# A change to a kernel

A Trainium2 kernel in Tile. Each change is traced through the code before it is run; then its result is given, and at the end why.

## The inputs

From the reference program:

~~~python
kernel_name = 'mk_adj_preln_d2_adj_512_d2737d'
def setup_inputs(seed: int = 0):
    np.random.seed(seed)
    _w = jnp.asarray
    def _rec_inputs():
        import jax
        import jax.numpy as jnp
        _gk = jax.random.key(seed)
        x = 7.22e-05 + 1 * jax.random.normal(jax.random.fold_in(_gk, 1), (64, 256, 512), jnp.float32)
        _a = jax.random.bernoulli(jax.random.fold_in(_gk, 2), 0.03125, (256, 256))
        _af = _a.astype(jnp.float32)
        adj = _af
        return x, adj
    x, adj = _rec_inputs()
    def _L0_gnn_setup():
        import jax, jax.numpy as jnp
        import numpy as np
        B, N, D = (8, 2048, 512)
        key = jax.random.key(seed)
        k1, k2, k3, k4, k5 = jax.random.split(key, 5)
        neuron_states = jax.random.normal(k1, (B, N, D), dtype=jnp.float32)
        adjacency = jax.random.randint(k2, (N, N), 0, 2).astype(jnp.float32)
        scale = 1.0 / np.sqrt(D)
        Wq = jax.random.normal(k3, (D, D), dtype=jnp.float32) * scale
        Wk = jax.random.normal(k4, (D, D), dtype=jnp.float32) * scale
        Wv = jax.random.normal(k5, (D, D), dtype=jnp.float32) * scale
        return {'neuron_states': neuron_states, 'adjacency': adjacency, 'Wq': Wq, 'Wk': Wk, 'Wv': Wv}
    _L0_gnn_all = _L0_gnn_setup()
    _L0_gnn_in = {k: v for k, v in _L0_gnn_all.items() if k in ('Wq', 'Wk', 'Wv', )}
    del _L0_gnn_all
    def _L1_gnn_setup():
        import jax, jax.numpy as jnp
        import numpy as np
        B, N, D, O = (8, 4096, 512, 512)
        key = jax.random.key(seed)
        k1, k2, k3, k4 = jax.random.split(key, 4)
        x = jax.random.normal(k1, (B, N, D), dtype=jnp.float32)
        adj = jax.random.uniform(k2, (N, N), dtype=jnp.float32)
        weight = jax.random.normal(k3, (D, O), dtype=jnp.float32) * 0.02
        bias = jax.random.normal(k4, (O,), dtype=jnp.float32) * 0.02
        return {'x': x, 'adj': adj, 'weight': weight, 'bias': bias}
    _L1_gnn_all = _L1_gnn_setup()
    _L1_gnn_in = {k: v for k, v in _L1_gnn_all.items() if k in ('weight', 'bias', )}
    del _L1_gnn_all
    return {
        "x": x,
        "adj": adj,
        "L0_gnn_Wq": _L0_gnn_in["Wq"],
        "L0_gnn_Wk": _L0_gnn_in["Wk"],
        "L0_gnn_Wv": _L0_gnn_in["Wv"],
        "L1_gnn_weight": _L1_gnn_in["weight"],
        "L1_gnn_bias": _L1_gnn_in["bias"],
    }
~~~

## The kernel

This version passes the check below.

~~~python
from contextlib import ExitStack
import concourse.bass as bass
import concourse.tile as tile
from concourse import mybir
from concourse.bass import ts
from concourse.masks import make_identity
from concourse._compat import with_exitstack
F32 = mybir.dt.float32
F32R = mybir.dt.float32r
I32 = mybir.dt.int32
AF = mybir.ActivationFunctionType
ALU = mybir.AluOpType
EngineType = mybir.EngineType
EPS = 1e-5
@with_exitstack
def kernel_body(
    ctx: ExitStack,
    tc: tile.TileContext,
    x: bass.AP,
    adj: bass.AP,
    wq: bass.AP,
    wk: bass.AP,
    wv: bass.AP,
    weight: bass.AP,
    bias: bass.AP,
    out: bass.AP,
):
    nc = tc.nc
    P = 128
    B, N, D = x.shape
    DC = D // P
    NC = N // P
    NB = 2
    TC = NB * NC
    T = NB * N
    NP = B // NB
    HD = D // 2
    HT_ = T // 2
    HC = DC // 2
    S = 32
    xs = x.rearrange("(i b) (c p) d -> i p b c d", b=NB, p=P)
    outs = out.rearrange("(i b) (c p) d -> i p b c d", b=NB, p=P)
    const = ctx.enter_context(tc.tile_pool(name="const", bufs=1))
    twice = ctx.enter_context(tc.tile_pool(name="twice", bufs=2))
    work = ctx.enter_context(tc.tile_pool(name="work", bufs=1))
    whole = ctx.enter_context(tc.tile_pool(name="whole", bufs=2))
    small = ctx.enter_context(tc.tile_pool(name="small", bufs=3))
    ps_m = ctx.enter_context(tc.tile_pool(name="ps_m", bufs=8, space=bass.MemoryType.PSUM))
    X, H, HL, G, V, R, H2, Y = ({} for _ in range(8))
    ring = [const.tile([P, NB, NC, D], F32, name=f"x_ring{n}") for n in range(5)]
    blocks = const.tile([P, TC, DC, P], F32, name="blocks")
    def load(i, queue=nc.sync):
        X[i] = ring[i % len(ring)]
        queue.dma_start(out=X[i], in_=xs[i])
    wq_sb = work.tile([P, DC, D], F32, tag="g", name="wq_sb")
    wk_sb = twice.tile([P, DC, D], F32, tag="v", name="wk_sb")
    wv_sb = work.tile([P, DC, D], F32, tag="h2", name="wv_sb")
    adj_sb = work.tile([P, NC, N], F32, tag="placed", name="adj_sb")
    w_sb = const.tile([P, DC, D], F32, name="w_sb")
    bias_bc = const.tile([P, D], F32, name="bias_bc")
    nc.scalar.dma_start(out=adj_sb, in_=adj.rearrange("(c p) n -> p c n", p=P))
    for e in range(DC):
        nc.sync.dma_start(out=wq_sb[:, e], in_=wq[e * P : (e + 1) * P, :])
        nc.scalar.dma_start(out=wk_sb[:, e], in_=wk[e * P : (e + 1) * P, :])
    load(0)
    ones = const.tile([P, 1], F32, name="ones")
    nc.gpsimd.memset(ones, 1.0)
    warm = const.tile([P, P], F32, name="warm")
    nc.gpsimd.memset(warm, 0.0)
    ident = const.tile([P, P], F32, name="ident")
    make_identity(nc, ident)
    def load_wv():
        nc.scalar.dma_start(out=wv_sb, in_=wv.rearrange("(c p) d -> p c d", p=P))
    def load_w_and_bias():
        nc.scalar.dma_start(out=w_sb, in_=weight.rearrange("(c p) d -> p c d", p=P))
        nc.scalar.dma_start(
            out=bias_bc, in_=bass.AP(tensor=bias.tensor, offset=bias.offset, ap=[[0, P], [1, D]])
        )
    def flat(t):
        return t.rearrange("p b c d -> p (b c) d")
    def right_blocks(w):
        return lambda j, k: w[:, j * HC : (j + 1) * HC, k * HD : (k + 1) * HD]
    def right_operands(b, t):
        sub = nc.vector.tensor_sub
        diff = t[3] if len(t) > 3 else b(0, 1)
        steps = [
            lambda: sub(t[1], b(1, 1), b(0, 1)),
            lambda: sub(diff, b(0, 1), b(0, 0)),
            lambda: sub(t[0], b(1, 1), diff),
            lambda: sub(t[2], b(1, 0), t[0]),
        ]
        return {1: b(0, 0), 2: b(1, 0), 3: b(1, 1), 4: t[2], 5: diff, 6: t[0], 7: t[1]}, steps
    def weight_operands(w, name):
        t = const.tile([P, 3, HC, HD], F32, name=f"{name}_t")
        return right_operands(right_blocks(w), [t[:, n] for n in range(3)])
    def run(steps):
        for step in steps:
            step()
    def left_blocks(at):
        return lambda i, j: at[:, j * HC : (j + 1) * HC, i]
    def left_factors(a, s):
        v = nc.vector
        steps = [
            lambda: v.tensor_sub(s[0], a(0, 0), a(1, 0)),
            lambda: v.tensor_add(a(1, 0), a(1, 0), a(1, 1)),
            lambda: v.tensor_sub(s[1], a(1, 0), a(0, 0)),
            lambda: v.tensor_sub(s[2], a(0, 1), s[1]),
        ]
        return {1: a(0, 0), 2: a(0, 1), 3: s[2], 4: a(1, 1), 5: a(1, 0), 6: s[1], 7: s[0]}, steps
    def left_operands(pool, at, tag, i):
        s = pool.tile([P, 3, HC, HT_], F32, tag=tag, name=f"{tag}_{i}")
        return left_factors(left_blocks(at), [s[:, n] for n in range(3)])
    def winograd_steps(product, take, early=False):
        bank_a = ps_m.tile([P, 512], F32, tag="pm", name="bank_a")
        bank_c = ps_m.tile([P, 512], F32, tag="pm", name="bank_c")
        bank_b = ps_m.tile([P, 512], F32, tag="pm", name="bank_b")
        order = [
            (bank_a, 1, True, 0, 0, True),
            (bank_c, 5, True, 1, 1, True),
            (bank_a, 6, False, 0, 1, True),
            (bank_c, 3, False, 0, 1, False),
            (bank_a, 7, False, 1, 1, False),
            (bank_b, 2, True, 0, 0, False),
            (bank_a, 4, False, 1, 0, True),
        ]
        if early:
            order.insert(1, order.pop(5))
        def step(bank, n, start, i, k, first):
            product(bank, n, start)
            take(i, k, bank, first)
        return [(lambda args=args: step(*args)) for args in order]
    def winograd(product, take, side={}, early=False):
        for at, step in enumerate(winograd_steps(product, take, early)):
            step()
            run(side.get(at, ()))
    def product_tokens_moving(left, right):
        def product(bank, n, start):
            for e in range(HC):
                for d in range(HC):
                    nc.tensor.matmul(
                        bank[:, e * HT_ : (e + 1) * HT_], right[n][:, d, ts(e, P)], left[n][:, d, :],
                        start=(start and e == 0 and d == 0), stop=(d == HC - 1),
                        skip_group_check=True,
                    )
        return product
    def product_weights_moving(left, right):
        def product(bank, n, start):
            for b in range(NB):
                for d in range(HC):
                    nc.tensor.matmul(
                        bank[:, b * HD : (b + 1) * HD], left[n][:, d, ts(b, P)], right[n][:, d, :],
                        start=(start and b == 0 and d == 0), stop=(d == HC - 1),
                        skip_group_check=True,
                    )
        return product
    def product_of_tokens(left, right):
        def product(bank, n, start):
            for b in range(NB):
                for d in range(HC):
                    nc.tensor.matmul(
                        bank[:, ts(b, P)], right[n][:, d, ts(b, P)], left[n][:, d, ts(b, P)],
                        start=(start and b == 0 and d == 0), stop=(d == HC - 1),
                        skip_group_check=True,
                    )
        return product
    def norm(src):
        st = small.tile([P, TC, 6], F32, tag="st", name="st")
        mv = small.tile([P, TC, 2], F32, tag="mv", name="mv")
        rs = small.tile([P, TC], F32, tag="rs", name="rs")
        nb = small.tile([P, TC], F32, tag="nb", name="nb")
        def chunk(c):
            nc.vector.bn_stats(st[:, c, :], src[:, c, :])
            nc.vector.bn_aggr(mv[:, c, :], st[:, c, :])
        def root():
            nc.vector.tensor_scalar(rs, mv[:, :, 1], 0.0, EPS, op0=ALU.max, op1=ALU.add)
            nc.scalar.activation(rs, rs, AF.Sqrt)
        def end():
            nc.vector.reciprocal(rs, rs)
            nc.vector.scalar_tensor_tensor(nb, mv[:, :, 0], -1.0, rs, op0=ALU.mult, op1=ALU.mult)
        def relu(dst, c):
            nc.scalar.activation(
                dst, src[:, c, :], AF.Relu, bias=nb[:, c : c + 1], scale=rs[:, c : c + 1]
            )
        return [(lambda c=c: chunk(c)) for c in range(TC)], root, end, relu
    def norm_by_scalar(src, scratch):
        sm = small.tile([P, TC], F32, tag="sm", name="sm")
        sq = small.tile([P, TC], F32, tag="sq", name="sq")
        rs = small.tile([P, TC], F32, tag="rs", name="rs")
        nb = small.tile([P, TC], F32, tag="nb", name="nb")
        def total(c):
            nc.scalar.activation(scratch[:, c, :], src[:, c, :], AF.Copy, accum_out=sm[:, c : c + 1])
        def mean():
            nc.vector.tensor_single_scalar(sm, sm, -1.0 / D, op=ALU.mult)
        def square(c):
            nc.scalar.activation(
                scratch[:, c, :], src[:, c, :], AF.Square, bias=sm[:, c : c + 1],
                accum_out=sq[:, c : c + 1],
            )
        def root():
            nc.vector.tensor_scalar(sq, sq, 0.0, EPS * D, op0=ALU.max, op1=ALU.add)
            nc.scalar.activation(rs, sq, AF.Sqrt, scale=1.0 / D)
        def end():
            nc.vector.reciprocal(rs, rs)
            nc.vector.tensor_tensor(nb, sm, rs, ALU.mult)
        def relu(c):
            nc.scalar.activation(
                scratch[:, c, :], src[:, c, :], AF.Relu, bias=nb[:, c : c + 1], scale=rs[:, c : c + 1]
            )
        def each(f):
            return [(lambda c=c: f(c)) for c in range(TC)]
        return each(total), mean, each(square), root, end, each(relu)
    def ln0(i):
        if i == 0:
            H[i] = blocks.rearrange("p c d e -> p c (d e)")
        else:
            H[i] = work.tile([P, TC, D], F32, tag="hy", name=f"h_{i}")
        h = H[i]
        chunks, root, end, relu = norm(flat(X[i]))
        return chunks, root, end, [(lambda c=c: relu(h[:, c, :], c)) for c in range(TC)]
    def ln0_by_scalar(i):
        H[i] = work.tile([P, TC, D], F32, tag="hy", name=f"h_{i}")
        return norm_by_scalar(flat(X[i]), H[i])
    def new_ht(i):
        return twice.tile([P, DC, NC, NB * P], F32, tag="ht", name=f"ht_{i}")
    def transposes_by_matmul(i):
        h, ht = H.pop(i), new_ht(i)
        for d in range(DC):
            pt = ps_m.tile([P, T], F32, tag="pm", name="pt")
            for half in range(NC):
                for b in range(NB):
                    nc.tensor.transpose(
                        pt[:, ts(half * NB + b, P)], h[:, b * NC + half, ts(d, P)], ident
                    )
            nc.scalar.copy(ht[:, d].rearrange("p h t -> p (h t)"), pt)
        HL[i], sums = left_operands(twice, ht, "hs", i)
        return sums
    def place_blocks(i):
        h = H.pop(i)
        hv = h.rearrange("p c (d e) -> p c d e", e=P)
        for j in range(P // S):
            for k in range(P // S):
                nc.sync.dma_start(
                    out=blocks[ts(j, S), :, :, ts(k, S)], in_=hv[ts(k, S), :, :, ts(j, S)]
                )
    def transpose_blocks(i):
        ht = new_ht(i)
        by_half = blocks.rearrange("p (b h) d n -> p b h d n", b=NB)
        def step(d, half):
            nc.vector.transpose(
                ht[:, d, half].rearrange("p (b n) -> p b n", b=NB), by_half[:, :, half, d]
            )
        HL[i], sums = left_operands(twice, ht, "hs", i)
        return [(lambda d=d, k=k: step(d, k)) for d in range(DC) for k in range(NC)], sums
    def project_g(i, side={}):
        g = work.tile([P, DC, NC, HT_], F32, tag="g", name=f"g_{i}")
        def take(t, k, bank, first):
            dst = g[:, k * HC : (k + 1) * HC, t, :]
            src = bank.rearrange("p (e t) -> p e t", e=HC)
            if first:
                nc.scalar.copy(dst, src)
            else:
                nc.vector.tensor_add(dst, src, dst)
        winograd(product_tokens_moving(HL[i], m_right), take, side)
        G[i] = g
    def spare_blocks():
        room = blocks.rearrange("p c d e -> p (c d e)")
        return [room[:, ts(n, 512)].rearrange("p (a b) -> p a b", a=2) for n in range(3)]
    def g_operands(i, room=None):
        g = G[i]
        if room is None:
            t = work.tile([P, 3, HC, HT_], F32, tag="ys", name=f"gt_{i}")
            room = [t[:, n] for n in range(3)]
        G[i], steps = right_operands(lambda j, k: g[:, j * HC : (j + 1) * HC, k], room)
        return steps
    def v_products(i):
        V[i] = twice.tile([P, NB, NC, D], F32, tag="v", name=f"v_{i}")
        def take(t, k, bank, first):
            dst = V[i][:, :, t, k * HD : (k + 1) * HD]
            src = bank.rearrange("p (b e) -> p b e", b=NB)
            if first:
                nc.scalar.copy(dst, src)
            else:
                nc.vector.tensor_add(dst, src, dst)
        return product_weights_moving(HL[i], wv_right), take
    def project_v(i, side={}):
        winograd(*v_products(i), side)
    def scores(i, side={}, by_matmul=False):
        left, right = HL.pop(i), G.pop(i)
        rel = work.tile([P, NB, NC, N], F32, tag="rel", name=f"rel_{i}")
        placed = work.tile([P, NB, NC, NC, P], F32, tag="placed", name=f"placed_{i}")
        turned = work.tile([P, NB, NC, NC, P], F32, tag="turned", name=f"turned_{i}")
        rn = small.tile([P, NB, NC], F32, tag="rn", name="rn")
        R[i] = turned, rel
        def take(t, k, bank, first):
            dst = rel[:, :, k, ts(t, P)]
            src = bank[:, :HT_].rearrange("p (b m) -> p b m", b=NB)
            if first:
                nc.scalar.copy(dst, src)
            else:
                nc.vector.tensor_add(dst, src, dst)
        def mask(k):
            nc.vector.tensor_mul(
                rel[:, :, k], rel[:, :, k], adjt_sb[:, k : k + 1, :].to_broadcast([P, NB, N])
            )
        def square_sum(b, k):
            nc.scalar.activation(
                placed[:, b, k].rearrange("p t n -> p (t n)"), rel[:, b, k], AF.Square,
                accum_out=rn[:, b, k : k + 1],
            )
        def root():
            nc.scalar.activation(rn, rn, AF.Sqrt)
        def inverse():
            nc.vector.reciprocal(rn, rn)
        def scale(b, k):
            nc.scalar.activation(rel[:, b, k], rel[:, b, k], AF.Copy, scale=rn[:, b, k : k + 1])
        def place():
            rv = rel.rearrange("p b k (t m) -> p (b k t) m", m=P)
            pv = placed.rearrange("p b k t n -> p (b k t) n")
            for j in range(P // S):
                for k in range(P // S):
                    nc.sync.dma_start(out=pv[ts(j, S), :, ts(k, S)], in_=rv[ts(k, S), :, ts(j, S)])
        def turn(b, k):
            nc.vector.transpose(turned[:, b, :, k], placed[:, b, k])
        def each(f):
            return [(lambda b=b, k=k: f(b, k)) for k in range(NC) for b in range(NB)]
        def turn_at_once():
            for b in range(NB):
                pt = ps_m.tile([P, T], F32, tag="pm", name="pr")
                for t in range(NC):
                    for k in range(NC):
                        nc.tensor.transpose(
                            pt[:, ts(t * NC + k, P)], rel[:, b, k, ts(t, P)], ident
                        )
                nc.scalar.copy(turned[:, b].rearrange("p t k n -> p (t k n)"), pt)
        winograd(product_of_tokens(left, right), take, side)
        if by_matmul:
            masks = [lambda: mask(0), lambda: mask(1)]
            return masks, each(square_sum), root, inverse, rn, turn_at_once
        return (
            [lambda: mask(0), lambda: mask(1)], each(square_sum), root, inverse, each(scale), place,
            each(turn),
        )
    def attend(i, side={}, scale=None):
        rel, v, xt = R.pop(i)[0], flat(V.pop(i)), flat(X[i])
        for b in range(NB):
            for n in range(NC):
                c = b * NC + n
                pm = ps_m.tile([P, 512], F32, tag="pm", name="pu")
                for m in range(NC):
                    nc.tensor.matmul(
                        pm[:, :D], rel[:, b, m, n], v[:, b * NC + m, :],
                        start=(m == 0), stop=(m == NC - 1),
                    )
                if scale is None:
                    nc.vector.tensor_add(xt[:, c, :], pm[:, :D], xt[:, c, :])
                else:
                    nc.vector.scalar_tensor_tensor(
                        xt[:, c, :], pm[:, :D], scale[:, b, n : n + 1], xt[:, c, :],
                        op0=ALU.mult, op1=ALU.add,
                    )
                run(side.get(c, ()))
    def attend_operands(i):
        turned, rel = R.pop(i)
        v, t = V.pop(i), spare_blocks()
        room = rel.rearrange("p b k m -> p (b k m)")
        left, left_steps = left_factors(
            lambda n, m: turned[:, :, m, n],
            [room[:, ts(j, HT_)].rearrange("p (b n) -> p b n", b=NB) for j in range(3)],
        )
        right, right_steps = right_operands(
            lambda m, k: v[:, :, m, ts(k, HD)], t
        )
        R[i] = left, right
        return right_steps, left_steps
    def attend_and_v(i, side):
        xt, (left, right) = X[i], R.pop(i)
        def product(bank, n, start):
            for b in range(NB):
                nc.tensor.matmul(
                    bank[:, ts(b, HD)], left[n][:, b], right[n][:, b],
                    start=(start and b == 0), stop=True, skip_group_check=True,
                )
        def take(t, k, bank, first):
            dst = xt[:, :, t, ts(k, HD)]
            nc.vector.tensor_add(dst, bank.rearrange("p (b e) -> p b e", b=NB), dst)
        both = zip(winograd_steps(product, take), winograd_steps(*v_products(i + 1)))
        for at, (step, v_step) in enumerate(both):
            step()
            v_step()
            run(side.get(at, ()))
    def ln1(i, exact):
        xt = flat(X[i])
        chunks, root, end, relu = norm(xt)
        H2[i] = work.tile([P, 2, TC, D], F32R if exact else F32, tag="h2", name=f"h2_{i}")
        dst, whole_h = H2[i], {}
        if not exact:
            H2[i] = dst[:, 0]
        def relu_bias(c):
            if exact:
                whole_h[c] = whole.tile([P, D], F32, tag="h2c", name="h2c")
            relu(whole_h[c] if exact else dst[:, 0, c, :], c)
            nc.gpsimd.tensor_tensor(xt[:, c, :], xt[:, c, :], bias_bc, ALU.add)
        def upper(c):
            if exact:
                nc.scalar.copy(dst[:, 0, c, :], whole_h[c])
        def lower(c):
            if exact:
                nc.vector.tensor_sub(dst[:, 1, c, :], whole_h[c], dst[:, 0, c, :].bitcast(F32))
        def each(f):
            return [(lambda c=c: f(c)) for c in range(TC)]
        return chunks, root, end, each(relu_bias), each(upper), each(lower)
    def gather(i, exact, side={}):
        h2 = H2.pop(i)
        if exact:
            terms = [(h2[:, s], adjt_r[:, m, :], m) for m in range(NC) for s in range(2)]
        else:
            terms = [(h2, adjt_sb[:, m, :], m) for m in range(NC)]
        y = work.tile([P, DC, NC, NB, P], F32, tag="hy", name=f"yt_{i}")
        for b in range(NB):
            for d0 in range(0, DC, 2):
                pm = ps_m.tile([P, 2, N], F32, tag="pm", name="py")
                for d in range(2):
                    for n, (left, right, m) in enumerate(terms):
                        nc.tensor.matmul(
                            pm[:, d, :], left[:, b * NC + m, ts(d0 + d, P)], right,
                            start=(n == 0), stop=(n == len(terms) - 1),
                        )
                nc.scalar.copy(
                    y[:, d0 : d0 + 2, :, b, :], pm.rearrange("p d (h n) -> p d h n", h=NC)
                )
                run(side.get(b * 2 + d0 // 2, ()))
        Y[i], steps = left_operands(work, y.rearrange("p d h b n -> p d h (b n)"), "ys", i)
        return steps
    def mix(i, side={}, early=False):
        xt = X.pop(i)
        last, taken = i + 1 == NP, set()
        def take(t, k, bank, first):
            block = (slice(None), slice(None), t, slice(k * HD, (k + 1) * HD))
            nc.vector.tensor_add(xt[block], bank.rearrange("p (b e) -> p b e", b=NB), xt[block])
            if last and ((t, k) in taken or (t, k) == (1, 0)):
                nc.sync.dma_start(out=outs[i][block], in_=xt[block])
            taken.add((t, k))
        winograd(product_weights_moving(Y.pop(i), w_right), take, side, early)
        if not last:
            nc.gpsimd.dma_start(out=outs[i], in_=xt)
    def by_slot(*works):
        side = {}
        for work_items in works:
            for n, items in work_items.items():
                side[n] = side.get(n, []) + list(items)
        return side
    def layer_1(parts):
        root, end, relus, uppers, lowers = parts
        return {
            0: [root, end, relus[0], relus[1]],
            1: [uppers[0], uppers[1]],
            2: [lowers[0], relus[2], lowers[1], relus[3]],
            3: [uppers[2], uppers[3]],
            4: [lowers[2]],
            5: [lowers[3]],
        }
    def before_pairs():
        root_table = small.tile([P, 1], F32, tag="rt", name="root_table")
        nc.scalar.activation(root_table, ones, AF.Sqrt)
        pz = ps_m.tile([P, 512], F32, tag="pm", name="pz")
        for _ in range(8):
            nc.tensor.matmul(pz[:, :P], warm, warm, start=True, stop=True)
        m_left, left_steps = left_operands(
            work, wq_sb.rearrange("p c (h n) -> p c h n", h=NC), "ys", "m"
        )
        wk_t = work.tile([P, 4, HC, HD], F32, tag="hy", name="wk_t")
        m_factors, right_steps = right_operands(right_blocks(wk_sb), [wk_t[:, n] for n in range(4)])
        low = work.tile([P, NC * N], I32, tag="rel", name="low")
        stats, root, end, relus = ln0(0)
        def look():
            nc.vector.tensor_single_scalar(
                low, adj_sb.rearrange("p c n -> p (c n)").bitcast(I32), 0xFFF, op=ALU.bitwise_and
            )
            nc.vector.tensor_reduce(low_max, low, axis=mybir.AxisListType.X, op=ALU.max)
            pf = ps_m.tile([P, 512], F32, tag="pm", name="pf")
            nc.tensor.matmul(pf[0:1, 0:1], low_max, ones, start=True, stop=True)
            nc.vector.tensor_copy(low_any, pf[0:1, 0:1])
        def transpose_adj():
            pt = ps_m.tile([P, 512], F32, tag="pm", name="pta")
            for m in range(NC):
                for n in range(NC):
                    nc.tensor.transpose(
                        pt[:, m * N + n * P : m * N + (n + 1) * P], adj_sb[:, n, ts(m, P)], ident
                    )
            nc.scalar.copy(adjt_sb, pt[:, : NC * N].rearrange("p (m n) -> p m n", m=NC))
        def transpose_wv():
            for d in range(DC):
                pt = ps_m.tile([P, 512], F32, tag="pm", name="ptw")
                for e in range(DC):
                    nc.tensor.transpose(pt[:, ts(e, P)], wv_sb[:, e, ts(d, P)], ident)
                if d < HC:
                    nc.scalar.copy(wvt_sb[:, d, :], pt[:, :D])
                else:
                    nc.vector.tensor_copy(wvt_sb[:, d, :], pt[:, :D])
        def take(t, k, bank, first):
            dst = m_sb[:, t * HC : (t + 1) * HC, k * HD : (k + 1) * HD]
            src = bank.rearrange("p (c e) -> p c e", c=HC)
            if first:
                nc.scalar.copy(dst, src)
            else:
                nc.vector.tensor_add(dst, src, dst)
        look()
        transpose_adj()
        run([right_steps[1], left_steps[0], left_steps[1]])
        winograd(product_weights_moving(m_left, m_factors), take, {
            0: [load_wv],
            1: [left_steps[2], right_steps[2]],
            2: stats[0:2] + [lambda: load(1, nc.scalar)],
            3: [left_steps[3]] + stats[2:4] + [root, right_steps[0], lambda: load(2, nc.scalar)],
            4: [end] + relus + [right_steps[3]],
            5: m_steps[0:3] + [transpose_wv],
            6: m_steps[3:4],
        }, early=True)
    adjt_sb = const.tile([P, NC, N], F32, name="adjt_sb")
    adjt_r = const.tile([P, NC, N], F32R, name="adjt_r")
    low_max = const.tile([P, 1], F32, name="low_max")
    low_any = const.tile([1, 1], I32, name="low_any")
    m_sb = const.tile([P, DC, D], F32, name="m_sb")
    wvt_sb = const.tile([P, DC, D], F32, name="wvt_sb")
    m_right, m_steps = weight_operands(m_sb, "m")
    wv_right, wv_steps = weight_operands(wvt_sb, "wv")
    w_right, w_steps = weight_operands(w_sb, "w")
    in_order = {EngineType.PE, EngineType.DVE, EngineType.Activation}
    with tc.manual_schedule(engines=in_order):
        before_pairs()
    inexact = nc.values_load(low_any[0:1, 0:1], min_val=0, max_val=P * 0xFFF)
    assert NP > 5
    def pairs(exact):
        with tc.manual_schedule(engines=in_order):
            sums = first_pairs(exact)
            for i in range(1, NP - 3):
                if i + 4 < NP:
                    load(i + 4)
                sums = steady(i, exact, sums)
            last_pairs(exact, sums)
    def first_pairs(exact):
        sums = transposes_by_matmul(0)
        stats, root, end, relus = ln0(1)
        run(sums)
        project_g(0, {
            0: stats[0:1] + [lambda: load(3, nc.scalar)],
            1: stats[1:2] + [lambda: load(4, nc.scalar)],
            2: stats[2:4] + [root, load_w_and_bias], 3: [end] + relus,
            4: wv_steps[0:2], 5: wv_steps[2:3], 6: wv_steps[3:4],
        })
        place_blocks(1)
        turned1, sums1 = transpose_blocks(1)
        gs = g_operands(0)
        stats, root, end, relus = ln0(2)
        project_v(0, {
            0: gs[0:2], 1: gs[2:3] + stats[0:1], 2: gs[3:4] + stats[1:2], 3: stats[2:3],
            4: stats[3:4] + [root], 5: [end], 6: turned1[0:2],
        })
        masks, squares, norm_root, inverse, scales, place, turns = scores(0, {
            0: turned1[2:4], 1: turned1[4:6], 2: turned1[6:8], 3: relus[0:1] + sums1[0:1],
            4: relus[1:2] + sums1[1:2], 5: relus[2:3], 6: relus[3:4],
        })
        place_blocks(2)
        stats, root, end, relus = ln0(3)
        project_g(1, {
            0: sums1[2:4] + masks[0:1], 1: masks[1:2] + squares[0:2] + stats[0:1],
            2: squares[2:4] + stats[1:2], 3: [norm_root] + stats[2:3],
            4: [inverse] + scales + [place] + stats[3:4] + [root], 5: [end] + w_steps[0:1],
            6: w_steps[1:4],
        })
        gs = g_operands(1)
        turned2, sums2 = transpose_blocks(2)
        project_v(1, {
            0: gs[0:2], 1: gs[2:3] + turned2[0:2], 2: gs[3:4] + turned2[2:4] + relus[0:2],
            3: turned2[4:6] + relus[2:4], 4: turned2[6:8], 5: turns[0:2], 6: turns[2:4],
        })
        place_blocks(3)
        masks, squares, norm_root, inverse, scales, place, turns = scores(1, {
            0: sums2[0:1], 1: sums2[1:2], 2: sums2[2:3], 6: sums2[3:4],
        })
        stats, *parts = ln1(0, exact)
        attend(0, by_slot({c: [stats[c]] for c in range(TC)}, {
            0: masks[0:1], 1: masks[1:2] + squares[0:2], 2: squares[2:4] + [norm_root],
        }))
        turned3, sums3 = transpose_blocks(3)
        if exact:
            nc.vector.tensor_copy(adjt_r, adjt_sb)
        project_g(2, by_slot(layer_1(parts), {
            1: [inverse], 3: scales + [place], 4: turned3[0:1], 5: turned3[1:2], 6: turned3[2:4],
        }))
        v_steps, rel_steps = attend_operands(1)
        y_steps = gather(0, exact, {0: turned3[4:6], 1: turned3[6:7], 2: turned3[7:8]})
        run(y_steps[0:2])
        mix(0, {
            0: y_steps[2:3], 1: y_steps[3:4] + v_steps[0:1], 2: v_steps[1:2], 3: v_steps[2:4],
            4: turns, 5: rel_steps,
        })
        return sums3
    def steady(i, exact, sums):
        gs = g_operands(i + 1)
        totals, mean, row_squares, root0, end0, relus0 = ln0_by_scalar(i + 3)
        stats, root, end, relus, uppers, lowers = ln1(i, exact)
        halves = [stats[b * NC + t] for t in range(NC) for b in range(NB)]
        attend_and_v(i, {
            0: totals[0:2], 1: totals[2:4] + [mean], 2: row_squares[0:2] + gs[0:2],
            3: row_squares[2:4] + [root0, end0] + gs[2:3], 4: relus0[0:2] + gs[3:4] + sums[0:1],
            5: relus0[2:4] + sums[1:3], 6: sums[3:4] + halves[0:2],
        })
        place_blocks(i + 3)
        masks, squares, norm_root, inverse, scales, place, turns = scores(i + 1, {
            0: halves[2:3], 1: halves[3:4] + [root], 2: [end], 3: relus[0:1],
            4: relus[1:2], 5: uppers[0:1], 6: uppers[1:2],
        })
        turned, sums = transpose_blocks(i + 3)
        project_g(i + 2, {
            0: masks[0:1] + lowers[0:1] + relus[2:3],
            1: masks[1:2] + lowers[1:2] + relus[3:4],
            2: uppers[2:4] + squares[0:2],
            3: lowers[2:3] + squares[2:4] + [norm_root],
            4: lowers[3:4] + [inverse] + scales + [place],
            5: turned[0:3],
            6: turned[3:8],
        })
        v_steps, rel_steps = attend_operands(i + 1)
        y_steps = gather(i, exact, {n: v_steps[n : n + 1] for n in range(4)})
        run(y_steps[0:2])
        mix(i, {0: y_steps[2:3], 1: y_steps[3:4], 4: turns, 5: rel_steps})
        return sums
    def last_pairs(exact, sums):
        a, b, c = NP - 3, NP - 2, NP - 1
        gs = g_operands(b)
        stats, root, end, relus, uppers, lowers = ln1(a, exact)
        halves = [stats[e * NC + t] for t in range(NC) for e in range(NB)]
        attend_and_v(a, {
            1: sums[0:1], 2: gs[0:2], 3: gs[2:3], 4: gs[3:4], 5: sums[1:2], 6: halves[0:2],
        })
        masks, squares, norm_root, inverse, scales, place, turns = scores(b, {
            0: halves[2:3], 1: halves[3:4] + [root], 2: [end], 3: relus[0:1],
            4: relus[1:2], 5: uppers[0:1], 6: uppers[1:2] + sums[2:4],
        })
        project_g(c, {
            0: masks[0:1] + lowers[0:1] + relus[2:3],
            1: masks[1:2] + lowers[1:2] + relus[3:4],
            2: uppers[2:4] + squares[0:2],
            3: lowers[2:3] + squares[2:4] + [norm_root],
            4: lowers[3:4] + [inverse] + scales + [place],
        })
        y_steps = gather(a, exact)
        gs = g_operands(c, spare_blocks())
        project_v(c, {
            0: gs[0:1], 1: gs[1:2], 2: gs[2:3] + y_steps[0:1], 3: gs[3:4], 4: y_steps[1:2],
            5: y_steps[2:4], 6: turns,
        })
        masks, squares, norm_root, inverse, rn, turn_at_once = scores(c, by_matmul=True)
        stats, *parts = ln1(b, exact)
        attend(b, by_slot({n: [stats[n]] for n in range(TC)}, {
            1: masks[0:1], 2: masks[1:2] + squares[0:2], 3: squares[2:4],
        }))
        mix(a, by_slot({0: [norm_root, inverse]}, layer_1(parts)))
        turn_at_once()
        y_steps = gather(b, exact)
        stats, *parts = ln1(c, exact)
        attend(c, {0: [stats[0], y_steps[0]], 1: [stats[1], y_steps[1]], 2: [stats[2]], 3: [stats[3]]}, rn)
        mix(b, by_slot({0: y_steps[2:3], 1: y_steps[3:4]}, layer_1(parts)))
        y_steps = gather(c, exact)
        run(y_steps[0:2])
        mix(c, {0: y_steps[2:4]})
    first = dict(X), H[0]
    with tc.If(inexact < 1) as either:
        pairs(True)
    X.update(first[0])
    H[0] = first[1]
    with either.Else():
        pairs(False)
_INS = ["x", "adj", "L0_gnn_Wq", "L0_gnn_Wk", "L0_gnn_Wv", "L1_gnn_weight", "L1_gnn_bias"]
_OUTS = [((64, 256, 512), "float32")]
def kernel(**inputs):
    import numpy as _np
    import concourse.bacc as _bacc
    import concourse.tile as _tile
    from concourse import mybir as _mybir
    from concourse.bass_utils import run_bass_kernel_spmd as _run
    nc = _bacc.Bacc("TRN2", target_bir_lowering=False, num_devices=1)
    arrays, args = {}, []
    for name in _INS:
        a = _np.ascontiguousarray(inputs[name])
        arrays[f"in_{name}_dram"] = a
        args.append(nc.dram_tensor(f"in_{name}_dram", a.shape, _mybir.dt.from_np(a.dtype), kind="ExternalInput").ap())
    for i, (shape, dtype) in enumerate(_OUTS):
        dt = _mybir.dt.from_np(_np.dtype(dtype))
        args.append(nc.dram_tensor(f"out_{i}_dram", shape, dt, kind="ExternalOutput").ap())
    with _tile.TileContext(nc) as tc:
        kernel_body(tc, *args)
    r = _run(nc, [arrays], core_ids=[0])
    got = tuple(r.results[0][f"out_{i}_dram"] for i in range(len(_OUTS)))
    return got[0]
~~~

## The check

Each version is built for the chip and then run in the instruction-level simulator with its race detector on. The run must end, and the outputs must be finite and agree with the reference within bounds. A version can fail by a data race, a semaphore race, a deadlock, NaN or inf, wrong values, a read of memory that it has not written, or a refusal by the build. The simulator fills memory that was never written with NaN and refuses most reads of bytes that still belong to an earlier tile. Tile gives a tile its slot at its first write; tiles of one tag take their slots in the order in which the code first writes them, while other ready work may be reordered; a deadlock over slots is found when the kernel is built.

## Change 1, to the kernel above

~~~diff
--- before.py
+++ after.py
@@ -46,7 +46,7 @@
     whole = ctx.enter_context(tc.tile_pool(name="whole", bufs=2))
     small = ctx.enter_context(tc.tile_pool(name="small", bufs=3))
     ps_m = ctx.enter_context(tc.tile_pool(name="ps_m", bufs=8, space=bass.MemoryType.PSUM))
-    X, H, HL, G, V, R, H2, Y = ({} for _ in range(8))
+    X, H, HL, G, V, R, H2, Y, HL2, Y2 = ({} for _ in range(10))
     ring = [const.tile([P, NB, NC, D], F32, name=f"x_ring{n}") for n in range(5)]
     blocks = const.tile([P, TC, DC, P], F32, name="blocks")
     def load(i, queue=nc.sync):
@@ -93,6 +93,11 @@
     def weight_operands(w, name):
         t = const.tile([P, 3, HC, HD], F32, name=f"{name}_t")
         return right_operands(right_blocks(w), [t[:, n] for n in range(3)])
+    def second_right(factor, name):
+        t = const.tile([P, 4, P], F32, name=f"{name}_t")
+        return right_operands(lambda j, k: factor[:, j, ts(k, P)], [t[:, n] for n in range(4)])
+    def second_left(factor, room):
+        return left_factors(lambda i, j: factor[:, j, ts(i, P)], [room[:, n] for n in range(3)])
     def run(steps):
         for step in steps:
             step()
@@ -129,8 +134,43 @@
             product(bank, n, start)
             take(i, k, bank, first)
         return [(lambda args=args: step(*args)) for args in order]
+    def second_level(matmul, add):
+        bank = ps_m.tile([P, 512], F32, tag="pm", name="bank_d")
+        at_a, at_b, at_c = (bank[:, ts(r, P)] for r in range(3))
+        def group_1():
+            matmul(at_a, 1, True)
+            matmul(at_c, 5, False)
+            add(0, 0, at_a)
+            add(1, 1, at_c)
+        def group_2():
+            matmul(at_a, 6, False)
+            matmul(at_c, 3, False)
+            add(0, 1, at_a)
+        def group_3():
+            matmul(at_a, 7, False)
+            matmul(at_b, 2, False)
+            add(1, 1, at_a)
+            add(0, None, bank[:, P : 3 * P])
+        def group_4():
+            matmul(at_a, 4, False)
+            add(1, 0, at_a)
+        return group_1, group_2, group_3, group_4
+    def two_level_steps(product, take, matmul, add, spacer):
+        one, five, six, three, seven, _, four = winograd_steps(product, take)
+        groups = second_level(matmul, add)
+        return [
+            lambda: run([one]),
+            lambda: run([five, groups[0]]),
+            lambda: run([six, groups[1]]),
+            lambda: run([three, groups[2]]),
+            lambda: run([seven]),
+            lambda: run([spacer, groups[3]] if spacer else [groups[3]]),
+            lambda: run([four]),
+        ]
     def winograd(product, take, side={}, early=False):
-        for at, step in enumerate(winograd_steps(product, take, early)):
+        run_steps(winograd_steps(product, take, early), side)
+    def run_steps(steps, side):
+        for at, step in enumerate(steps):
             step()
             run(side.get(at, ()))
     def product_tokens_moving(left, right):
@@ -234,6 +274,10 @@
             nc.scalar.copy(ht[:, d].rearrange("p h t -> p (h t)"), pt)
         HL[i], sums = left_operands(twice, ht, "hs", i)
         return sums
+    def second_of_h(i):
+        room = work.tile([P, 3, P], F32, tag="hs2", name=f"hs2_{i}")
+        HL2[i], steps = second_left(HL[i][2], room)
+        return steps
     def place_blocks(i):
         h = H.pop(i)
         hv = h.rearrange("p c (d e) -> p c d e", e=P)
@@ -251,7 +295,7 @@
             )
         HL[i], sums = left_operands(twice, ht, "hs", i)
         return [(lambda d=d, k=k: step(d, k)) for d in range(DC) for k in range(NC)], sums
-    def project_g(i, side={}):
+    def project_g(i, side={}, second=False, spacer=None):
         g = work.tile([P, DC, NC, HT_], F32, tag="g", name=f"g_{i}")
         def take(t, k, bank, first):
             dst = g[:, k * HC : (k + 1) * HC, t, :]
@@ -260,7 +304,21 @@
                 nc.scalar.copy(dst, src)
             else:
                 nc.vector.tensor_add(dst, src, dst)
-        winograd(product_tokens_moving(HL[i], m_right), take, side)
+        product = product_tokens_moving(HL[i], m_right)
+        if not second:
+            winograd(product, take, side)
+        else:
+            def matmul(out, n, start):
+                nc.tensor.matmul(
+                    out, m_second[n], HL2[i][n], start=start, stop=True, skip_group_check=True
+                )
+            def add(t, k, sums):
+                if k is None:
+                    dst, sums = g[:, 0:HC, 0, ts(t, P)], sums.rearrange("p (e t) -> p e t", e=HC)
+                else:
+                    dst = g[:, k, 0, ts(t, P)]
+                nc.vector.tensor_add(dst, sums, dst)
+            run_steps(two_level_steps(product, take, matmul, add, spacer), side)
         G[i] = g
     def spare_blocks():
         room = blocks.rearrange("p c d e -> p (c d e)")
@@ -284,6 +342,17 @@
         return product_weights_moving(HL[i], wv_right), take
     def project_v(i, side={}):
         winograd(*v_products(i), side)
+    def second_weights_moving(left, right, x):
+        def matmul(out, n, start):
+            nc.tensor.matmul(out, left[n], right[n], start=start, stop=True, skip_group_check=True)
+        def add(b, k, sums):
+            dst = x[:, b, 0, 0:HD] if k is None else x[:, b, 0, ts(k, P)]
+            nc.vector.tensor_add(dst, sums, dst)
+        return matmul, add
+    def v_steps_by_two_levels(i):
+        products = v_products(i)
+        second = second_weights_moving(HL2.pop(i), wv_second, V[i])
+        return two_level_steps(*products, *second, None)
     def scores(i, side={}, by_matmul=False):
         left, right = HL.pop(i), G.pop(i)
         rel = work.tile([P, NB, NC, N], F32, tag="rel", name=f"rel_{i}")
@@ -372,7 +441,7 @@
         )
         R[i] = left, right
         return right_steps, left_steps
-    def attend_and_v(i, side):
+    def attend_steps(i):
         xt, (left, right) = X[i], R.pop(i)
         def product(bank, n, start):
             for b in range(NB):
@@ -383,9 +452,11 @@
         def take(t, k, bank, first):
             dst = xt[:, :, t, ts(k, HD)]
             nc.vector.tensor_add(dst, bank.rearrange("p (b e) -> p b e", b=NB), dst)
-        both = zip(winograd_steps(product, take), winograd_steps(*v_products(i + 1)))
-        for at, (step, v_step) in enumerate(both):
-            step()
+        return winograd_steps(product, take)
+    def attend_and_v(i, first_done, steps, side):
+        for at, (step, v_step) in enumerate(zip(steps, v_steps_by_two_levels(i + 1))):
+            if at or not first_done:
+                step()
             v_step()
             run(side.get(at, ()))
     def ln1(i, exact):
@@ -409,29 +480,35 @@
         def each(f):
             return [(lambda c=c: f(c)) for c in range(TC)]
         return chunks, root, end, each(relu_bias), each(upper), each(lower)
-    def gather(i, exact, side={}):
+    def gather_steps(i, exact):
         h2 = H2.pop(i)
         if exact:
             terms = [(h2[:, s], adjt_r[:, m, :], m) for m in range(NC) for s in range(2)]
         else:
             terms = [(h2, adjt_sb[:, m, :], m) for m in range(NC)]
         y = work.tile([P, DC, NC, NB, P], F32, tag="hy", name=f"yt_{i}")
-        for b in range(NB):
-            for d0 in range(0, DC, 2):
-                pm = ps_m.tile([P, 2, N], F32, tag="pm", name="py")
-                for d in range(2):
-                    for n, (left, right, m) in enumerate(terms):
-                        nc.tensor.matmul(
-                            pm[:, d, :], left[:, b * NC + m, ts(d0 + d, P)], right,
-                            start=(n == 0), stop=(n == len(terms) - 1),
-                        )
-                nc.scalar.copy(
-                    y[:, d0 : d0 + 2, :, b, :], pm.rearrange("p d (h n) -> p d h n", h=NC)
-                )
-                run(side.get(b * 2 + d0 // 2, ()))
-        Y[i], steps = left_operands(work, y.rearrange("p d h b n -> p d h (b n)"), "ys", i)
+        def step(b, d0):
+            pm = ps_m.tile([P, 2, N], F32, tag="pm", name="py")
+            for d in range(2):
+                for n, (left, right, m) in enumerate(terms):
+                    nc.tensor.matmul(
+                        pm[:, d, :], left[:, b * NC + m, ts(d0 + d, P)], right,
+                        start=(n == 0), stop=(n == len(terms) - 1),
+                    )
+            nc.scalar.copy(
+                y[:, d0 : d0 + 2, :, b, :], pm.rearrange("p d (h n) -> p d h n", h=NC)
+            )
+        Y[i], sums = left_operands(work, y.rearrange("p d h b n -> p d h (b n)"), "ys", i)
+        return [(lambda b=b, d0=d0: step(b, d0)) for b in range(NB) for d0 in range(0, DC, 2)], sums
+    def gather(i, exact, side={}):
+        steps, sums = gather_steps(i, exact)
+        run_steps(steps, side)
+        return sums
+    def second_of_y(i):
+        room = work.tile([P, 3, P], F32, tag="ys2", name=f"ys2_{i}")
+        Y2[i], steps = second_left(Y[i][2], room)
         return steps
-    def mix(i, side={}, early=False):
+    def mix(i, side={}, early=False, spacer=None):
         xt = X.pop(i)
         last, taken = i + 1 == NP, set()
         def take(t, k, bank, first):
@@ -440,7 +517,12 @@
             if last and ((t, k) in taken or (t, k) == (1, 0)):
                 nc.sync.dma_start(out=outs[i][block], in_=xt[block])
             taken.add((t, k))
-        winograd(product_weights_moving(Y.pop(i), w_right), take, side, early)
+        product = product_weights_moving(Y.pop(i), w_right)
+        if i in Y2:
+            second = second_weights_moving(Y2.pop(i), w_second, xt)
+            run_steps(two_level_steps(product, take, *second, spacer), side)
+        else:
+            winograd(product, take, side, early)
         if not last:
             nc.gpsimd.dma_start(out=outs[i], in_=xt)
     def by_slot(*works):
@@ -525,6 +607,9 @@
     m_right, m_steps = weight_operands(m_sb, "m")
     wv_right, wv_steps = weight_operands(wvt_sb, "wv")
     w_right, w_steps = weight_operands(w_sb, "w")
+    m_second, m_second_steps = second_right(m_right[2], "m2")
+    wv_second, wv_second_steps = second_right(wv_right[2], "wv2")
+    w_second, w_second_steps = second_right(w_right[2], "w2")
     in_order = {EngineType.PE, EngineType.DVE, EngineType.Activation}
     with tc.manual_schedule(engines=in_order):
         before_pairs()
@@ -533,11 +618,12 @@
     def pairs(exact):
         with tc.manual_schedule(engines=in_order):
             sums = first_pairs(exact)
+            attends = attend_steps(1)
             for i in range(1, NP - 3):
                 if i + 4 < NP:
                     load(i + 4)
-                sums = steady(i, exact, sums)
-            last_pairs(exact, sums)
+                sums, attends = steady(i, exact, sums, attends, first_done=i > 1)
+            last_pairs(exact, sums, attends)
     def first_pairs(exact):
         sums = transposes_by_matmul(0)
         stats, root, end, relus = ln0(1)
@@ -572,11 +658,12 @@
         turned2, sums2 = transpose_blocks(2)
         project_v(1, {
             0: gs[0:2], 1: gs[2:3] + turned2[0:2], 2: gs[3:4] + turned2[2:4] + relus[0:2],
-            3: turned2[4:6] + relus[2:4], 4: turned2[6:8], 5: turns[0:2], 6: turns[2:4],
+            3: turned2[4:6] + relus[2:4], 4: turned2[6:8] + wv_second_steps,
+            5: m_second_steps + turns[0:2], 6: turns[2:4],
         })
         place_blocks(3)
         masks, squares, norm_root, inverse, scales, place, turns = scores(1, {
-            0: sums2[0:1], 1: sums2[1:2], 2: sums2[2:3], 6: sums2[3:4],
+            0: sums2[0:1], 1: sums2[1:2], 2: sums2[2:3], 6: sums2[3:4] + w_second_steps,
         })
         stats, *parts = ln1(0, exact)
         attend(0, by_slot({c: [stats[c]] for c in range(TC)}, {
@@ -589,49 +676,57 @@
             1: [inverse], 3: scales + [place], 4: turned3[0:1], 5: turned3[1:2], 6: turned3[2:4],
         }))
         v_steps, rel_steps = attend_operands(1)
+        h_second = second_of_h(2)
         y_steps = gather(0, exact, {0: turned3[4:6], 1: turned3[6:7], 2: turned3[7:8]})
         run(y_steps[0:2])
         mix(0, {
             0: y_steps[2:3], 1: y_steps[3:4] + v_steps[0:1], 2: v_steps[1:2], 3: v_steps[2:4],
-            4: turns, 5: rel_steps,
+            4: turns, 5: rel_steps, 6: h_second,
         })
         return sums3
-    def steady(i, exact, sums):
+    def steady(i, exact, sums, attends, first_done):
         gs = g_operands(i + 1)
         totals, mean, row_squares, root0, end0, relus0 = ln0_by_scalar(i + 3)
         stats, root, end, relus, uppers, lowers = ln1(i, exact)
         halves = [stats[b * NC + t] for t in range(NC) for b in range(NB)]
-        attend_and_v(i, {
-            0: totals[0:2], 1: totals[2:4] + [mean], 2: row_squares[0:2] + gs[0:2],
-            3: row_squares[2:4] + [root0, end0] + gs[2:3], 4: relus0[0:2] + gs[3:4] + sums[0:1],
-            5: relus0[2:4] + sums[1:3], 6: sums[3:4] + halves[0:2],
+        attend_and_v(i, first_done, attends, {
+            0: totals[0:2] + sums[0:2], 1: totals[2:4] + [mean] + sums[2:4],
+            2: row_squares[0:2] + gs[0:2], 3: row_squares[2:4] + [root0, end0] + gs[2:3],
+            4: relus0[0:2] + gs[3:4], 5: relus0[2:4], 6: halves[0:2],
         })
         place_blocks(i + 3)
+        h_second = second_of_h(i + 2)
         masks, squares, norm_root, inverse, scales, place, turns = scores(i + 1, {
-            0: halves[2:3], 1: halves[3:4] + [root], 2: [end], 3: relus[0:1],
-            4: relus[1:2], 5: uppers[0:1], 6: uppers[1:2],
+            0: halves[2:3], 1: halves[3:4], 2: [root, end], 3: relus[0:1],
+            4: relus[1:2], 5: uppers[0:1], 6: uppers[1:2] + h_second,
         })
         turned, sums = transpose_blocks(i + 3)
+        y_products, y_steps = gather_steps(i, exact)
         project_g(i + 2, {
             0: masks[0:1] + lowers[0:1] + relus[2:3],
             1: masks[1:2] + lowers[1:2] + relus[3:4],
-            2: uppers[2:4] + squares[0:2],
-            3: lowers[2:3] + squares[2:4] + [norm_root],
-            4: lowers[3:4] + [inverse] + scales + [place],
-            5: turned[0:3],
-            6: turned[3:8],
-        })
+            2: uppers[2:4] + squares[0:2] + turned[0:2],
+            3: lowers[2:3] + squares[2:4] + [norm_root] + turned[2:4],
+            4: lowers[3:4] + [inverse] + scales + [place] + turned[4:5],
+            5: turned[5:8],
+        }, second=True, spacer=y_products[0])
         v_steps, rel_steps = attend_operands(i + 1)
-        y_steps = gather(i, exact, {n: v_steps[n : n + 1] for n in range(4)})
+        run(v_steps[0:2])
+        run_steps(y_products[1:], {0: v_steps[2:3], 1: v_steps[3:4]})
         run(y_steps[0:2])
-        mix(i, {0: y_steps[2:3], 1: y_steps[3:4], 4: turns, 5: rel_steps})
-        return sums
-    def last_pairs(exact, sums):
+        y_second = second_of_y(i)
+        attends = attend_steps(i + 1)
+        mix(i, {
+            0: y_steps[2:3], 1: y_steps[3:4], 2: y_second[0:2], 3: y_second[2:4],
+            4: turns, 5: rel_steps,
+        }, spacer=attends[0])
+        return sums, attends
+    def last_pairs(exact, sums, attends):
         a, b, c = NP - 3, NP - 2, NP - 1
         gs = g_operands(b)
         stats, root, end, relus, uppers, lowers = ln1(a, exact)
         halves = [stats[e * NC + t] for t in range(NC) for e in range(NB)]
-        attend_and_v(a, {
+        attend_and_v(a, True, attends, {
             1: sums[0:1], 2: gs[0:2], 3: gs[2:3], 4: gs[3:4], 5: sums[1:2], 6: halves[0:2],
         })
         masks, squares, norm_root, inverse, scales, place, turns = scores(b, {
~~~

### Trace

1. The diff, in order.
- New dictionaries HL2 and Y2.
- `second_right` makes const `[P,4,P]` tiles; `second_left` calls `left_factors` on sub-blocks of a factor.
- `second_level` uses one PSUM tile bank_d (tag "pm") in three 128-column regions.
- `two_level_steps` drops product 2 and inserts groups 0-3.
- `second_of_h` adds tag "hs2"; `project_g` gains `second` and `spacer`.
- `second_weights_moving` and `v_steps_by_two_levels` cover V.
- `attend_and_v` is split, so its first step can run inside the previous mix.
- `gather` becomes steps; `second_of_y` adds tag "ys2"; `mix` gains the second level.
- m2, wv2 and w2 are built in `first_pairs`; the slots in `steady` move.

2. Space and shapes. Added bytes per partition: three const tiles of 4*128*4 = 2048, plus hs2 and ys2 of 3*128*4 = 1536 each, 9216 in all. The total cannot be formed cheaply, because tag sizes are maxima. `m_right[2]` is b(1,0), shape [128,2,256]; `factor[:, j, ts(k,P)]` is [128,128]. Each matmul is K=128, M=128, N=128, one bank, fp32. Legal.

3. Does bank_d accumulate correctly? `matmul(at_a, 1, True)` is the only start. The Trainium skill's PSUM page states that such a first matmul clears the written bits of the whole bank on the quadrants it writes, and that later matmuls without it overwrite where the bit is clear and add where it is set. So at_c's product 5 and at_b's product 2 overwrite, while 6, 7, 4 and 3 add. `bank[:, P : 3 * P]` is at_b then at_c, added to (0,0) and (0,1), as in the one-level order. This closes.

4. Do the pm slots suffice? bank_b of a two-level call is never written and takes no slot. At the peak, attend holds a, c, b and V holds a, c, d: six of eight. In mix, three plus the next attend's bank_a is four. The order of first writes follows the code, and each bank's takes follow its products. No cycle.

5. Is the early attend step ready? In mix, step 5 runs `run([spacer, groups[3]])`. It needs left[1] = `turned[:, :, 0, 0]` and right[1] = v block (0,0). `turns` run in slot 4, one step earlier; `rel_steps` in slot 5 write other operands. On i=1, `first_done` is False and step 0 runs in place; for i=2..28 and in `last_pairs` it is skipped. Closed by `4: turns`.

6. Is the gather spacer ready? `y_products[0]` runs in project_g step 5 with b=0 and chunks 0 and 1; `lowers[0:1]` and `lowers[1:2]` ran in slots 0 and 1, and uppers 0 and 1 in scores. The "hy" tile's earlier owner, h of i+3, was read by `place_blocks` before the scores. Fine.

7. HL2 on the first trip. `h_second = second_of_h(2)` runs in slot 6 of mix(0), after sums2[3] in scores(1) slot 6. In steady(1), `v_steps_by_two_levels(2)` pops HL2[2], all four steps done. For pair 3, `sums[2:4]` now run in slot 1, before h_second(3) in scores(2) slot 6, and project_g(3) reads it afterwards. In the last trip, i=28 makes HL2[30], popped by `attend_and_v(29, ...)`. Every HL2 read has its writer.

8. What does `left_factors` do to its source? `v.tensor_add(a(1, 0), a(1, 0), a(1, 1))` writes in place. With factor = HL[2][2] = ht[:, 2:4, 0], a(1,0) is ht[:, 2, 0, 128:256]. Does anything read it later as the first-level operand? V no longer does. But `scores(2)` in steady(1) runs `product_of_tokens(left, right)` for all seven n; for n=2, b=1, d=0 it reads `left[2][:, 0, 128:256]`, now L0+L1. Could G compensate? right[2] is g chunks 2 and 3, while the second-level adds touch only chunks 0 and 1. So rel[:, 1, 0, 0:128] gains an extra r0*L1 term over 128 of the 512 dims. Scores of the odd batch of pairs 2 to 30 are wrong. Values stay finite; the error is large relative to the score.

9. Now Y2 in mix(1). `y_second = second_of_y(i)` returns four steps: [0] writes room 0, [1] writes a(1,0) in place, [2] writes room 1, [3] writes room 2. The side table is `2: y_second[0:2], 3: y_second[2:4]`. In `run_steps`, `step()` comes before `run(side.get(at, ()))`.
- Step 1: `[five, groups[0]]`. group_1 multiplies 1 and 5; left[5] is a(1,0), not yet summed by y_second[1]. A wrong operand.
- Step 2: `[six, groups[1]]`. group_2 multiplies 6 and 3; left[6] = room[:,1], left[3] = room[:,2].
- After step 2, slot 2: y_second[0] makes the first write to ys2_1 at all.
- After step 3, slot 3: room 1 and room 2 are written.

10. Could a reordering save step 9? Dependencies are recorded in code order, and a write traced after a read cannot be made to precede it; PE and DVE are also under `manual_schedule`. Is ys2 filled by anything else? Tag "ys2" is used only in `second_of_y`, and i=1 is the first call. So on the first trip, matmuls read rooms 1 and 2 of a tile that no instruction has written. On later trips the bytes would belong to the earlier pair's ys2 tile. mix(0) and the mixes of a, b and c have no Y2, so only steady mixes are hit. Both If branches trace `steady`.

11. Weighing. Two faults hold on every schedule. The scores corruption (step 8) executes earlier but would show only when outputs are compared. The read of ys2_1 before its first write (steps 9 and 10) is met when that matmul is built or executed, before any comparison. It might instead surface as NaN in PSUM, or as a builder refusal, but its nature is a read of never-written memory. The forecast is a failure by that read.

Verdict before the run: it reads memory that it has not written, or goes out of bounds (chance of passing: 3 in 100).

### Result

The version read memory that it had not written, or went out of bounds.

~~~text
RuntimeError: Attempt to read data for sbuf tensor ys2_1_1304 (id: 117) accessed memory that's uninitialized
~~~

## Trying a fix

Steps 9 and 10 found this: in `ys2_1_1304` (id 117), `ys2_1` is the tile of `second_of_y(1)`, read before `y_second` wrote it. The repair must issue those sums before their groups, after `y_steps[3]`, and give step 8's overwritten `HL` block a separate destination.

~~~diff
--- before.py
+++ after.py
@@ -98,5 +98,5 @@
         return right_operands(lambda j, k: factor[:, j, ts(k, P)], [t[:, n] for n in range(4)])
     def second_left(factor, room):
-        return left_factors(lambda i, j: factor[:, j, ts(i, P)], [room[:, n] for n in range(3)])
+        return left_factors(lambda i, j: factor[:, j, ts(i, P)], room)
     def run(steps):
         for step in steps:
@@ -106,11 +106,12 @@
     def left_factors(a, s):
         v = nc.vector
+        total = s[3] if len(s) > 3 else a(1, 0)
         steps = [
             lambda: v.tensor_sub(s[0], a(0, 0), a(1, 0)),
-            lambda: v.tensor_add(a(1, 0), a(1, 0), a(1, 1)),
-            lambda: v.tensor_sub(s[1], a(1, 0), a(0, 0)),
+            lambda: v.tensor_add(total, a(1, 0), a(1, 1)),
+            lambda: v.tensor_sub(s[1], total, a(0, 0)),
             lambda: v.tensor_sub(s[2], a(0, 1), s[1]),
         ]
-        return {1: a(0, 0), 2: a(0, 1), 3: s[2], 4: a(1, 1), 5: a(1, 0), 6: s[1], 7: s[0]}, steps
+        return {1: a(0, 0), 2: a(0, 1), 3: s[2], 4: a(1, 1), 5: total, 6: s[1], 7: s[0]}, steps
     def left_operands(pool, at, tag, i):
         s = pool.tile([P, 3, HC, HT_], F32, tag=tag, name=f"{tag}_{i}")
@@ -276,6 +277,6 @@
         return sums
     def second_of_h(i):
-        room = work.tile([P, 3, P], F32, tag="hs2", name=f"hs2_{i}")
-        HL2[i], steps = second_left(HL[i][2], room)
+        room = work.tile([P, 4, P], F32, tag="hs2", name=f"hs2_{i}")
+        HL2[i], steps = second_left(HL[i][2], [room[:, n] for n in range(4)])
         return steps
     def place_blocks(i):
@@ -507,5 +508,5 @@
     def second_of_y(i):
         room = work.tile([P, 3, P], F32, tag="ys2", name=f"ys2_{i}")
-        Y2[i], steps = second_left(Y[i][2], room)
+        Y2[i], steps = second_left(Y[i][2], [room[:, n] for n in range(3)])
         return steps
     def mix(i, side={}, early=False, spacer=None):
@@ -718,5 +719,5 @@
         attends = attend_steps(i + 1)
         mix(i, {
-            0: y_steps[2:3], 1: y_steps[3:4], 2: y_second[0:2], 3: y_second[2:4],
+            0: y_steps[2:4] + y_second[0:2], 1: y_second[2:4],
             4: turns, 5: rel_steps,
         }, spacer=attends[0])
~~~

Slot 0 now supplies factors 5 and 7 before `groups[0]`, and slot 1 supplies 6 and 3 before `groups[1]`. `y_steps[3]` still reads its block before the sum changes it. The fourth `hs2` room leaves `left[2]` intact for `scores`. It adds 512 bytes to a total near 210,000 of roughly 212,992 per partition. PSUM order is unchanged; a tight allocation or an untested numerical slip remains the risk. Chance of passing: 88 in 100.

The patched version passed the check.

The pass confirms that the patched lines close the unwritten read and that the outputs agree with the reference; the patched version was not run on a chip. The patch cures the fault and keeps the change. It gives up some spreading: four sums now stand in slot 0, ahead of the takes of step 1 in the in-order vector queue. The `HL` hunk was not tested alone, so the run does not prove it necessary.

## Why change 1 failed

The rule is the code's own order: an operand traced as read before its producer is read before that producer has written it, and Tile makes a write traced after a read of the same bytes wait for that read, so nothing moves the producer ahead, with `manual_schedule` or without. Before the change no `ys2` tile existed, and `mix` ran product 2 at the first level from blocks that `gather` had already written. A chip would be harmed too: the matmuls would take whatever those SBUF bytes held (not run).

The trace in hindsight. The forecast before the first run was right. Step 9 decided it, by setting the groups' steps against the `y_second` slots, and step 10 closed the way out through reordering.

The failing run settles that bytes of an unwritten tile were read; step 11's alternatives of NaN or a builder refusal did not occur. Step 8's second fault is sound by the code, but that run ended before any outputs were compared, so no run shows it alone. The patched version does not have it, since `total` is `s[3]` for `second_of_h`, a fourth block of the room. `second_of_y` still sums in place, which is safe because `y_steps[3]` is traced earlier and `mix` no longer runs the first-level product 2 there. Step 9's unsummed product 5 is cured as well. Step 8's size of the error and step 10's remark on later trips were not tested.

To carry over. When a change feeds matmuls from operands built in side slots, list each group's step beside the slot that writes its operand, counting a slot as after its step. Where factors are built in place, also check who still reads the old block.
